# A change to a kernel

A Trainium2 kernel in Tile for eight cores. Each change is traced through the code before it is run; then its result is given, and at the end why.

## The inputs

From the reference program:

~~~python
kernel_name = 'mk_flamingo_gated_d1_seqx_r4_ec1fc5'
~~~

The reference program's inputs, by name, type and shape, before any split over the cores:

~~~text
x: bfloat16 [32, 256, 256]
ctx_1024: bfloat16 [32, 77, 256]
g_xattn: bfloat16 [1]
g_ffn: bfloat16 [1]
L0_xattn_ln_g: bfloat16 [256]
L0_xattn_ln_b: bfloat16 [256]
L0_xattn_w_in: bfloat16 [1024, 256]
L0_xattn_wp_w1: bfloat16 [128, 256]
L0_xattn_wp_b1: bfloat16 [128]
L0_xattn_wp_ln_g: bfloat16 [128]
L0_xattn_wp_ln_b: bfloat16 [128]
L0_xattn_wp_w2: bfloat16 [3, 128]
L0_xattn_wp_b2: bfloat16 [3]
L0_xattn_w_out: bfloat16 [256, 1024]
L0_xattn_b_out: bfloat16 [256]
L0_ffn_Wq: bfloat16 [256, 256]
L0_ffn_Wk: bfloat16 [256, 256]
L0_ffn_Wv: bfloat16 [256, 256]
L0_ffn_Wo: bfloat16 [256, 256]
L0_ffn_Wff: bfloat16 [256, 256]
~~~

## The kernel

This version passes the check below. Parts that the changes do not touch are left out, as marked.

~~~python
import contextlib
import numpy as np
import concourse.bass as bass
from concourse import mybir
from concourse.libnrt import (
    PhysicalAddress,
    get_dma_mask_from_physical,
    logical_to_physical_core_id,
)
BF = mybir.dt.bfloat16
F32 = mybir.dt.float32
I32 = mybir.dt.int32
ALU = mybir.AluOpType
ACT = mybir.ActivationFunctionType
AX = mybir.AxisListType
NB = 4
M = 77
H = 8
NTOK = 8192.0
NCTX = 32.0 * 77.0
CH = ("core_a", "core_b", "hbm")
def input_shard_spec():
    return {
        "x": (CH, None, None),
        "ctx_1024": (CH, None, None),
    }
# ... lines 27 to 55 left out
        engines = [e for e in range(16) if mask >> e & 1][:8]
# ... lines 57 to 64 left out
def kernel(tc, ins, outs):
    nc = tc.nc
    V, S, G, T = nc.vector, nc.scalar, nc.gpsimd, nc.tensor
# ... lines 68 to 70 left out
    with contextlib.ExitStack() as es:
# ... lines 72 to 74 left out
        psB = es.enter_context(tc.psum_pool(name="psB", bufs=4))
        dr = es.enter_context(tc.tile_pool(name="dr", bufs=1, space=bass.MemoryType.DRAM))
        def big():
            return psA.tile([128, 1024], F32, name="big")
        def mm():
            return psB.tile([128, 512], F32, name="mm")
        def st():
            return mm()
        def q4(name, shape, dt=BF):
            return wk.tile(shape, dt, name=name, tag="q4", bufs=14)
        gat = cp.tile([128, NB, 8, 512], BF, name="gat")
        g8 = cp.tile([128, 8, 2, 260], BF, name="g8")
# ... lines 87 to 94 left out
        xs = cp.tile([128, NB, 2, 256], BF, name="xs")
        ctab = cp.tile([128, 400], F32, name="ctabs")
        gb = cp.tile([128, 2, 256], BF, name="gb")
        cx = cp.tile([M, NB, 256], BF, name="cx")
# ... lines 99 to 104 left out
        win = q4("win", [128, H, 256])
# ... lines 106 to 108 left out
        gg = cp.tile([128, 2], BF, name="gg")
        G.dma_start(out=gg[:, 0:1], in_=ins["g_xattn"][:].partition_broadcast(128))
        G.dma_start(out=gg[:, 1:2], in_=ins["g_ffn"][:].partition_broadcast(128))
        w1 = cp.tile([128, 256], BF, name="w1")
        nc.sync.dma_start(out=w1[:], in_=ins["L0_xattn_wp_w1"][:, :])
        wqkv = cp.tile([128, 3, 2, 256], BF, name="wqkv")
        for i, n in enumerate(("Wq", "Wk", "Wv")):
            nc.sync.dma_start(out=wqkv[:, i], in_=ins["L0_ffn_" + n].rearrange("(k p) c -> p k c", k=2))
        wof = cp.tile([128, 2, 512], BF, name="wof")
        nc.sync.dma_start(out=wof[:, :, 0:256], in_=ins["L0_ffn_Wo"].rearrange("(k p) c -> p k c", k=2))
        wff = cp.tile([128, 2, 256], BF, name="wff")
        nc.sync.dma_start(out=wff[:], in_=ins["L0_ffn_Wff"].rearrange("(k p) c -> p k c", k=2))
        wpr = cp.tile([8, 3, 128], BF, name="wpr")
        for i, n in enumerate(("wp_b1", "wp_ln_g", "wp_ln_b")):
            nc.sync.dma_start(out=wpr[:, i], in_=ins["L0_xattn_" + n][:].partition_broadcast(8))
        w2 = cp.tile([8, 3, 128], BF, name="w2")
        nc.sync.dma_start(out=w2[:], in_=ins["L0_xattn_wp_w2"][:, :].partition_broadcast(8))
        b2 = cp.tile([8, 3], BF, name="b2")
        nc.sync.dma_start(out=b2[:], in_=ins["L0_xattn_wp_b2"][:].partition_broadcast(8))
        bo = cp.tile([128, 256], BF, name="bo")
        nc.sync.dma_start(out=bo[:], in_=ins["L0_xattn_b_out"][:].partition_broadcast(128))
        adummy = cp.tile([1, 2], F32, name="adummy")
        V.memset(adummy[:], 0.0)
        S.activation(adummy[:, 1:2], adummy[:, 0:1], ACT.Exp)
        cpow = cp.tile([128, 2, 32], F32, name="cpow")
        V.memset(cpow[:, 0], -0.5)
        V.memset(cpow[:, 1], 0.5)
        ones_b = cp.tile([128, 1], BF, name="ones_b")
        V.memset(ones_b[:], 1.0)
        mean_b = cp.tile([128, 1], BF, name="mean_b")
        V.memset(mean_b[:], 1.0 / 128.0)
        ones8 = cp.tile([8, 128], F32, name="ones8")
        V.memset(ones8[:], 1.0)
        y = cp.tile([128, NB * 2, 258], BF, name="y")
        G.memset(y[:, :, 256:258], 1.0)
        pay = cp.tile([128, 2, 260], BF, name="pay")
        G.memset(pay[:], 0.0)
        tg = cp.tile([128, 2], F32, name="tg")
        def rsqrt(o, i, col=0):
            p, n = o.shape[0], o.shape[1]
            G.tensor_tensor(o, i, cpow[0:p, col, 0:n], op=ALU.pow)
        def newton(o, i, tmp):
            y0, a, c = tmp
            V.tensor_scalar(a.bitcast(I32), i.bitcast(I32), 1, None, op0=ALU.logical_shift_right)
            V.tensor_scalar(y0.bitcast(I32), a.bitcast(I32), -1, 0x5F3759DF, op0=ALU.mult, op1=ALU.add)
            V.scalar_tensor_tensor(a, y0, -0.5, y0, op0=ALU.mult, op1=ALU.mult)
            V.tensor_tensor(c, a, i, op=ALU.mult)
            V.scalar_tensor_tensor(y0, c, 1.5, y0, op0=ALU.add, op1=ALU.mult)
            V.scalar_tensor_tensor(a, y0, -0.5, y0, op0=ALU.mult, op1=ALU.mult)
            V.tensor_tensor(c, a, i, op=ALU.mult)
            V.scalar_tensor_tensor(o, c, 1.5, y0, op0=ALU.add, op1=ALU.mult)
        def ln_stats(xin, ntile, rows, double, tagn):
            mv = wk.tile([128, 4, 2], F32, name="mv", tag=tagn + "mv")
            bs = wk.tile([128, 4, 6], F32, name="bs", tag=tagn + "bs")
            for t in range(ntile):
                V.bn_stats(bs[0:rows, t], xin[:, t, :])
            for t in range(ntile):
                V.bn_aggr(mv[0:rows, t], bs[0:rows, t])
            rs = wk.tile([128, 5, 4], F32, name="rs", tag=tagn + "rs")
            vv = rs[0:rows, 1, 0:ntile]
            if double:
                V.tensor_scalar(vv, mv[0:rows, 0:ntile, 1], 1.0 + 1e-5, 1e-10, op0=ALU.mult, op1=ALU.add)
            else:
                V.tensor_scalar(vv, mv[0:rows, 0:ntile, 1], 1e-5, None, op0=ALU.add)
            newton(rs[0:rows, 0, 0:ntile], vv, [rs[0:rows, k, 0:ntile] for k in (2, 3, 4)])
            return mv, rs[:, 0]
        def ln_apply(o, xin, ntile, rows, mv, rs):
            for t in range(ntile):
                V.tensor_scalar(o[:, t, :], xin[:, t, :], mv[0:rows, t, 0:1], rs[0:rows, t : t + 1], op0=ALU.subtract, op1=ALU.mult)
        def ln_apply_act(o, xin, ntile, rows, mv, rs, tagn):
            nb = wk.tile([128, 4], F32, name="nb", tag=tagn + "nb")
            V.scalar_tensor_tensor(nb[0:rows, 0:ntile], mv[0:rows, 0:ntile, 0], -1.0, rs[0:rows, 0:ntile], op0=ALU.mult, op1=ALU.mult)
            for t in range(ntile):
                S.activation(o[:, t, :], xin[:, t, :], ACT.Identity, scale=rs[0:rows, t : t + 1], bias=nb[0:rows, t : t + 1])
        fill = cp.tile([128, 512], BF, name="fill")
        V.memset(fill[:], 0.0)
        def warm(p, n):
            for _ in range(n):
                T.matmul(p[:, 0:512], fill[:, 0:128], fill[:], start=True, stop=True)
        def keep(n, pool=mm):
            warm(pool(), n)
        cb = cp.tile([128, 384], BF, name="cb")
        G.tensor_copy(cb[:], ctab[:, 0:384])
        ident = cb[:, 0:128]
        tmat = cb[:, 0:256]
        offd = cb[:, 256:384]
        e77, ones_f = (ctab[:, c : c + 1] for c in (387, 388))
        qmask, qone, kmask = ([ctab[:, c + e : c + e + 1] for e in range(2)] for c in (390, 392, 394))
        S.activation(tg[:], gg[:], ACT.Tanh)
        WT = cp.tile([128, 2, H, 2, 128], BF, name="WT")
        wT, wcT = WT[:, :, :, 0], WT[:, :, :, 1]
        wbar = cp.tile([128, 2, H], BF, name="wbar")
        def w_in_part(k, q, on_act):
            for c in range(2):
                h0 = 4 * q + 2 * c
                p = mm()
                for i in range(2):
                    T.matmul(p[:, i * 256 : i * 256 + 256], win[:, h0 + i, k * 128 : k * 128 + 128], tmat, start=True, stop=True)
                o = WT[:, k, h0 : h0 + 2].rearrange("p h s c -> p (h s c)")
                if on_act:
                    S.copy(o, p[:])
                else:
                    V.tensor_copy(o, p[:])
        yh = [q4("yh", [128, 4, 256]) for g in range(2)]
        yc = cp.tile([M, NB, 256], BF, name="yc")
        ych = q4("ych", [M, NB, 256])
        cps = big()
        warm(cps, 16)
        def y_scale(g):
            yb = y[:, 4 * g : 4 * g + 4, 0:256]
            V.tensor_tensor(yh[g][:], yh[g][:], gb[:, 0:1, :].to_broadcast([128, 4, 256]), op=ALU.mult)
            V.tensor_tensor(yb, yh[g][:], gb[:, 1:2, :].to_broadcast([128, 4, 256]), op=ALU.add)
        def cov(g):
            for t in range(4 * g, 4 * g + 4):
                for mh in range(2):
                    T.matmul(cps[:, mh * 512 : mh * 512 + 257], y[:, t, mh * 128 : mh * 128 + 128], y[:, t, 0:257], start=(t == 0), stop=(t == 7))
        csq = cp.tile([M, 4, NB], F32, name="csq")
        nbc = cp.tile([M, 2, NB], F32, name="nbc")
        with tc.high_priority():
            xg = [xs[:, 2 * g : 2 * g + 2].rearrange("p b j d -> p (b j) d") for g in range(2)]
            for b in range(NB):
                scc = wk.tile([M, 256], BF, name="scc")
                S.activation(scc[:], cx[:, b], ACT.Square, accum_out=csq[:, 0, b : b + 1])
                scc = wk.tile([M, 256], BF, name="scc")
                S.activation(scc[:], cx[:, b], ACT.Copy, accum_out=csq[:, 1, b : b + 1])
            mv0 = ln_stats(xg[0], 4, 128, True, "l1")
            ln_apply(yh[0], xg[0], 4, 128, *mv0)
            mv1 = ln_stats(xg[1], 4, 128, True, "l1")
            ln_apply_act(yh[1], xg[1], 4, 128, *mv1, "l1")
            V.scalar_tensor_tensor(csq[:, 2], csq[:, 1], 1.0 / 65536.0, csq[:, 1], op0=ALU.mult, op1=ALU.mult)
            V.scalar_tensor_tensor(csq[:, 2], csq[:, 0], 1.0 / 256.0, csq[:, 2], op0=ALU.mult, op1=ALU.subtract)
            V.tensor_scalar(csq[:, 2], csq[:, 2], 0.0, 1e-5, op0=ALU.max, op1=ALU.add)
            rsqrt(nbc[:, 0], csq[:, 2])
            y_scale(0)
            cov(0)
            V.scalar_tensor_tensor(nbc[:, 1], csq[:, 1], -1.0 / 256.0, nbc[:, 0], op0=ALU.mult, op1=ALU.mult)
            for b in range(NB):
                S.activation(ych[:, b], cx[:, b], ACT.Identity, scale=nbc[:, 0, b : b + 1], bias=nbc[:, 1, b : b + 1])
            y_scale(1)
            cov(1)
            V.tensor_tensor(ych[:], ych[:], gb[0:M, 0:1, :].to_broadcast([M, NB, 256]), op=ALU.mult)
            V.tensor_tensor(yc[:], ych[:], gb[0:M, 1:2, :].to_broadcast([M, NB, 256]), op=ALU.add)
            ps = st()
            for k in range(2):
                for b in range(NB):
                    T.matmul(ps[:, k : k + 1], yc[:, b, k * 128 : k * 128 + 128], ones_b[0:M], start=(b == 0), stop=(b == NB - 1))
            S.copy(pay[:, :, 0:257], cps[:].rearrange("p (a b) -> p a b", a=2)[:, :, 0:257])
            S.copy(pay[:, :, 257], ps[:, 0:2])
            inc = cc.remote_dma_broadcast_einops(
                g8[:].rearrange("p r a b -> p r (a b)"), pay[:].rearrange("p a b -> p (a b)"), remote_sem=cc.sems[0], repeat="R p f -> S p R f"
            )
            cc.wait_inc(cc.sems[0], inc, acquire=[g8[:]])
        for k in range(2):
            for q in range(2):
                w_in_part(k, q, True)
        ps = st()
        for k in range(2):
            for h in range(H):
                T.matmul(ps[:, k * 8 + h : k * 8 + h + 1], win[:, h, k * 128 : k * 128 + 128], mean_b[:], start=True, stop=True)
        S.copy(wbar[:].rearrange("p k h -> p (k h)"), ps[:, 0:16])
        def y_transposed(b):
            yT = wk.tile([128, 2, 256], BF, name="yT", bufs=4)
            p = psB.tile([128, 2, 256], BF, name="trp2", tag="mm")
            for k in range(2):
                for j in range(2):
                    T.transpose(p[:, k, j * 128 : j * 128 + 128], y[:, 2 * b + j, k * 128 : k * 128 + 128], ident)
            V.tensor_copy(yT[:], p[:])
            return yT
        yTs = [y_transposed(0), y_transposed(1)]
        ycT = cp.tile([128, 2, NB, M], BF, name="ycT")
        ycp = psB.tile([128, 2, NB, 128], BF, name="ycp", tag="mm")
        for b in range(NB):
            for k in range(2):
                T.transpose(ycp[:, k, b, 0:M], yc[:, b, k * 128 : k * 128 + 128], ident[0:M, 0:M])
        V.tensor_copy(ycT[:], ycp[:, :, :, 0:M])
        def head_stats(ps, n, outs_inv, outs_ratio, tagn):
            sq = wk.tile([128, 128], F32, name="hsq", tag=tagn + "a", bufs=1)
            V.tensor_copy(sq[:, 0 : 2 * n], ps[:, 0 : 2 * n])
            t = wk.tile([128, 5, 64], F32, name="hst", tag=tagn + "b", bufs=1)
            t0, t1, y0, a, c = (t[:, k, 0:n] for k in range(5))
            i, mu = sq[:, 0:n], sq[:, n : 2 * n]
            V.tensor_scalar(a.bitcast(I32), i.bitcast(I32), 1, None, op0=ALU.logical_shift_right)
            V.tensor_tensor(t0, mu, mu, op=ALU.mult)
            V.tensor_scalar(y0.bitcast(I32), a.bitcast(I32), -1, 0x5F3759DF, op0=ALU.mult, op1=ALU.add)
            V.scalar_tensor_tensor(t0, t0, -128.0, i, op0=ALU.mult, op1=ALU.add)
            V.scalar_tensor_tensor(a, y0, -0.5, y0, op0=ALU.mult, op1=ALU.mult)
            V.tensor_scalar(t0, t0, 1.0 / 127.0, 0.0, op0=ALU.mult, op1=ALU.max)
            V.tensor_tensor(c, a, i, op=ALU.mult)
            V.tensor_scalar(t1, t0, 1.0, None, op0=ALU.add)
            V.scalar_tensor_tensor(y0, c, 1.5, y0, op0=ALU.add, op1=ALU.mult)
            V.reciprocal(t1, t1)
            V.scalar_tensor_tensor(a, y0, -0.5, y0, op0=ALU.mult, op1=ALU.mult)
            V.tensor_scalar(t0, t0, 1.0, 2.0, op0=ALU.min, op1=ALU.mult)
            V.tensor_tensor(c, a, i, op=ALU.mult)
            for o, lo, hi, rows in outs_inv:
                V.scalar_tensor_tensor(o, c[0:rows, lo:hi], 1.5, y0[0:rows, lo:hi], op0=ALU.add, op1=ALU.mult)
            for o, lo, hi, rows in outs_ratio:
                V.tensor_tensor(o, t0[0:rows, lo:hi], t1[0:rows, lo:hi], op=ALU.mult)
        fq, sqqs, mix, rqd = {}, {}, {}, {}
        def query(b, q, sq_on_act):
            if q == 0:
                fq[b] = q4("fq", [128, H, 256])
                sqqs[b] = q4("sqq", [128, H, 256])
            for c in range(2):
                h0 = q * 4 + c * 2
                f, s = fq[b][:, h0 : h0 + 2, :], sqqs[b][:, h0 : h0 + 2, :]
                p = mm()
                for i in range(2):
                    for k in range(2):
                        T.matmul(p[:, i * 256 : i * 256 + 256], wT[:, k, h0 + i], yTs[b][:, k], start=(k == 0), stop=(k == 1))
                S.copy(f.rearrange("p h n -> p (h n)"), p[:])
                V.tensor_tensor(s, f, f, op=ALU.mult)
        def query_norms(ps, b, n):
            c0 = (b % 2) * 16
            for j in range(2):
                for h in range(H):
                    c = c0 + h * 2 + j
                    T.matmul(ps[:, c : c + 1], sqqs[b][:, h, j * 128 : j * 128 + 128], ones_b[:], start=True, stop=True)
                for k in range(2):
                    T.matmul(ps[:, n + c0 : n + c0 + 16].rearrange("p (h j) -> p j h", j=2)[:, j], yTs[b][:, k, j * 128 : j * 128 + 128], wbar[:, k], start=(k == 0), stop=(k == 1))
        def query_rows(rr, g):
            pt = psB.tile([64, 128], BF, name="rrp", tag="mm")
            T.transpose(pt[:], rr[:], ident)
            rT = wk.tile([64, 128], BF, name="rT")
            V.tensor_copy(rT[:], pt[:])
            d = None
            if g == 1:
                d = dr.tile([64, 128], BF, name="rqd")
                nc.sync.dma_start(out=d[:, :], in_=rT[:])
            for i in range(2):
                b = 2 * g + i
                mix[b] = q4("mix", [78, H, 256])
                nc.sync.dma_start(out=mix[b][77:78].rearrange("o h (j n) -> o (h j) n", j=2), in_=rT[32 + 16 * i : 48 + 16 * i, :])
                rqd[b] = q4("rqb", [M, H, 256])
                if g == 1:
                    nc.sync.dma_start(out=rqd[b][:], in_=d[16 * i : 16 * i + 16, :].flatten().rearrange("(h n) -> h n", h=H).partition_broadcast(M))
                    continue
                for h0 in range(0, H, 2):
                    r = mm()
                    for k in range(4):
                        c = i * 16 + h0 * 2 + k
                        T.matmul(r[0:M, k * 128 : k * 128 + 128], ident[0:64, c : c + 1].to_broadcast([64, M]), rT[:], start=True, stop=True)
                    S.copy(rqd[b][:, h0 : h0 + 2].rearrange("p h n -> p (h n)"), r[0:M, :])
        fkT = cp.tile([128, H, NB, 78], BF, name="fkT")
        sqks = []
        def keys(hp):
            p = big()
            for i in range(2):
                for k in range(2):
                    T.matmul(p[:, i * 512 : i * 512 + NB * M], wT[:, k, 2 * hp + i], ycT[:, k].rearrange("p b m -> p (b m)"), start=(k == 0), stop=(k == 1))
            S.copy(
                fkT[:, 2 * hp : 2 * hp + 2, :, 0:M],
                p[:].rearrange("p (i c) -> p i c", i=2)[:, :, 0 : NB * M].rearrange("p i (b m) -> p i b m", b=NB),
            )
            if hp % 2 == 1:
                s = q4("sqk", [128, H // 2, NB, M])
                sl = fkT[:, 2 * hp - 2 : 2 * hp + 2, :, 0:M]
                V.tensor_tensor(s[:], sl, sl, op=ALU.mult)
                sqks.append(s)
        rkA = cp.tile([78, 32], F32, name="rkA")
        G.memset(rkA[:], 0.0)
        kr = cp.tile([M, 32], BF, name="kr")
        def key_norms(ps):
            for b in range(NB):
                for h in range(H):
                    c = 32 + b * 8 + h
                    T.matmul(ps[0:M, c : c + 1], sqks[h // 4][:, h % 4, b], ones_b[:], start=True, stop=True)
            for b in range(NB):
                for k in range(2):
                    T.matmul(ps[0:M, 96 + b * 8 : 104 + b * 8], ycT[:, k, b], wbar[:, k], start=(k == 0), stop=(k == 1))
        def first_stats(ps):
            rr = wk.tile([128, 64], BF, name="rr")
            head_stats(
                ps, 64, [(rr[:, 0:32], 0, 32, 128), (rkA[0:M, :], 32, 64, M)], [(rr[:, 32:64], 0, 32, 128), (kr[:], 32, 64, M)], "hs"
            )
            return rr
        def second_stats(ps):
            rr = wk.tile([128, 64], BF, name="rr")
            head_stats(ps, 32, [(rr[:, 0:32], 0, 32, 128)], [(rr[:, 32:64], 0, 32, 128)], "hs")
            return rr
        def key_sums():
            ps = st()
            for k in range(2):
                for b in range(NB):
                    T.matmul(ps[:, k * 32 + b * 8 : k * 32 + b * 8 + 8], yc[:, b, k * 128 : k * 128 + 128], kr[:, b * 8 : b * 8 + 8], start=True, stop=True)
            us = cp.tile([128, 2, NB, H], BF, name="us")
            S.copy(us[:].rearrange("p k b h -> p (k b h)"), ps[:, 0:64])
            return us
        def key_rows(us):
            ps = st()
            for h in range(H):
                for k in range(2):
                    T.matmul(ps[:, h * 4 : h * 4 + 4], wT[:, k, h], us[:, k, :, h], start=(k == 0), stop=(k == 1))
            S.copy(fkT[:, :, :, 77], ps[:, 0:32].rearrange("p (h b) -> p h b", h=H))
        woT = cp.tile([128, H, 256], BF, name="woT")
        w1T = cp.tile([128, 2, 128], BF, name="w1T")
        def w_out_part(o, q):
            p = psB.tile([128, 4, 128], BF, name="trp", tag="mm")
            for i in range(4):
                h = q * 4 + i
                T.transpose(p[:, i], wout[:, o, h * 128 : h * 128 + 128], ident)
            S.copy(woT[:, q * 4 : q * 4 + 4, o * 128 : o * 128 + 128], p[:])
        def w1_part():
            p = psB.tile([128, 4, 128], BF, name="trp", tag="mm")
            for k in range(2):
                T.transpose(p[:, k], w1[:, k * 128 : k * 128 + 128], ident)
            S.copy(w1T[:], p[:, 0:2])
        def wff_part():
            wo_T = cp.tile([128, 2, 256], BF, name="wo_T")
            p = psB.tile([128, 4, 128], BF, name="trp", tag="mm")
            for r in range(2):
                for c in range(2):
                    T.transpose(p[:, c * 2 + r], wof[:, r, c * 128 : c * 128 + 128], ident)
            S.copy(wo_T[:], p[:].rearrange("p (c r) f -> p c (r f)", c=2))
            p = mm()
            for r in range(2):
                for c in range(2):
                    T.matmul(p[:, r * 256 : r * 256 + 256], wo_T[:, c, r * 128 : r * 128 + 128], wff[:, c], start=(c == 0), stop=(c == 1))
            S.copy(wof[:, :, 256:512], p[:].rearrange("p (r f) -> p r f", r=2))
        cs = cp.tile([128, 2, 260], BF, name="cs")
        qkg = cp.tile([128, 2, H], BF, name="qkg")
        h1 = cp.tile([8, 128], F32, name="h1")
        hbs = cp.tile([8, 6], F32, name="hbs")
        hmv = cp.tile([8, 4], F32, name="hmv")
        l3 = cp.tile([8, 3, 128], F32, name="l3")
        lg = cp.tile([8, 4], F32, name="lg")
        we = cp.tile([8, 8], F32, name="we")
        aw = cp.tile([8, 2], F32, name="aw")
        dA = cp.tile([8, 2, 8], F32, name="dA")
        ab = cp.tile([78, 2, 8], F32, name="ab")
        sc = cp.tile([78, NB, 8], F32, name="sc")
        pq = cp.tile([128, H], F32, name="pq")
        ss = cp.tile([8, 2], F32, name="ss")
        dec = cp.tile([8, 1], F32, name="dec")
        def covariance_sum():
            csum = big()
            for a in range(2):
                for r in range(8):
                    T.matmul(csum[:, a * 512 : a * 512 + 260], ident, g8[:, r, a], start=(r == 0), stop=(r == 7))
            S.copy(cs[:], csum[:].rearrange("p (a b) -> p a b", a=2)[:, :, 0:260])
        def global_means():
            ps = st()
            for h in range(H):
                for k in range(2):
                    T.matmul(ps[:, 2 * h : 2 + 2 * h], wT[:, k, h], cs[:, k, 256:258], start=(k == 0), stop=(k == 1))
            V.tensor_scalar(qkg[:, 0], ps[:, 0:16].rearrange("p (h c) -> p c h", c=2)[:, 0], 1.0 / NTOK, None, op0=ALU.mult)
            V.tensor_scalar(qkg[:, 1], ps[:, 0:16].rearrange("p (h c) -> p c h", c=2)[:, 1], 1.0 / NCTX, None, op0=ALU.mult)
            ps = st()
            for k in range(2):
                T.matmul(ps[0:8, 0:128], qkg[:, k], w1T[:, k], start=(k == 0), stop=(k == 1))
            V.tensor_tensor(h1[:], ps[0:8, 0:128], wpr[:, 0], op=ALU.add)
        cw = q4("cw", [128, 2, 1024])
        fm = q4("fm", [128, 2, H, 128])
        def corr_left(mh):
            p = big()
            for c in range(2):
                for k in range(2):
                    T.matmul(p[:, c * 512 : c * 512 + 512].rearrange("p (h d) -> p h d", h=4), cs[:, k, mh * 128 : mh * 128 + 128], wcT[:, k, c * 4 : c * 4 + 4], start=(k == 0), stop=(k == 1))
            S.copy(cw[:, mh], p[:])
        def corr_right():
            p = big()
            for h in range(H):
                for k in range(2):
                    T.matmul(p[:, h * 128 : h * 128 + 128], wcT[:, k, h], cw[:, k, h * 128 : h * 128 + 128], start=(k == 0), stop=(k == 1))
            V.scalar_tensor_tensor(fm[:, 0], p[:].rearrange("p (h d) -> p h d", h=H), 1.0 / NTOK, offd.unsqueeze(1).to_broadcast([128, H, 128]), op0=ALU.mult, op1=ALU.mult)
            V.tensor_tensor(fm[:, 1], fm[:, 0], fm[:, 0], op=ALU.mult)
        def corr_norm():
            ps = st()
            for h in range(H):
                T.matmul(ps[:, h : h + 1], fm[:, 1, h], ones_b[:], start=True, stop=True)
            V.tensor_copy(pq[:], ps[:, 0:8])
            ps = st()
            T.matmul(ps[0:8, 0:1], pq[:], ones_f, start=True, stop=True)
            V.tensor_copy(ss[:, 0:1], ps[0:8, 0:1])
            rsqrt(ss[:, 1:2], ss[:, 0:1], 1)
            S.activation(dec[:], ss[:, 1:2], ACT.Exp, scale=-5.0 / 16384.0)
        def mlp_steps():
            yield V.bn_stats(hbs[:], h1[:])
            yield V.bn_aggr(hmv[:, 0:2], hbs[:])
            yield V.tensor_scalar(hmv[:, 2:3], hmv[:, 1:2], 1e-5, None, op0=ALU.add)
            rsqrt(hmv[:, 3:4], hmv[:, 2:3])
            yield
            yield V.tensor_scalar(h1[:], h1[:], hmv[:, 0:1], hmv[:, 3:4], op0=ALU.subtract, op1=ALU.mult)
            yield V.tensor_tensor(h1[:], h1[:], wpr[:, 1], op=ALU.mult)
            yield V.tensor_tensor(h1[:], h1[:], wpr[:, 2], op=ALU.add)
            yield V.scalar_tensor_tensor(l3[:], h1[:].unsqueeze(1).to_broadcast([8, 3, 128]), 0.0, w2[:], op0=ALU.max, op1=ALU.mult)
            yield V.tensor_reduce(lg[:, 0:3], l3[:], axis=AX.X, op=ALU.add)
            yield V.tensor_tensor(lg[:, 0:3], lg[:, 0:3], b2[:], op=ALU.add)
            yield V.tensor_reduce(lg[:, 3:4], lg[:, 0:3], axis=AX.X, op=ALU.max, negate=True)
            S.activation(we[:, 0:3], lg[:, 0:3], ACT.Exp, bias=lg[:, 3:4], accum_out=we[:, 3:4])
            yield
            yield V.reciprocal(we[:, 4:5], we[:, 3:4])
            yield V.tensor_tensor(we[:, 4:5], we[:, 4:5], tg[0:8, 0:1], op=ALU.mult)
        def head_scales():
            V.scalar_tensor_tensor(aw[:, 0:1], we[:, 1:2], dec[:], we[:, 0:1], op0=ALU.mult, op1=ALU.add)
            V.tensor_copy(aw[:, 1:2], we[:, 2:3])
            V.tensor_scalar(aw[:], aw[:], we[:, 4:5], None, op0=ALU.mult)
            for c in range(2):
                V.tensor_scalar(dA[:, c], ctab[0:8, 0:8], aw[:, c : c + 1], None, op0=ALU.mult)
            ps = st()
            T.matmul(ps[:, 0:16], ones8[:], dA[:].rearrange("p a b -> p (a b)"), start=True, stop=True)
            V.tensor_copy(ab[:].rearrange("p a b -> p (a b)"), ps[0:78, 0:16])
            V.tensor_tensor(sc[:], rkA[:].rearrange("p (b h) -> p b h", b=NB), ab[:, 0:1, :].to_broadcast([78, NB, 8]), op=ALU.mult)
            V.scalar_tensor_tensor(sc[:], ab[:, 1:2, :].to_broadcast([78, NB, 8]), e77[0:78], sc[:], op0=ALU.mult, op1=ALU.add)
        def similarity(b, q):
            for c in range(2):
                p = mm()
                h0 = q * 4 + c * 2
                for i in range(2):
                    T.matmul(p[0:M, i * 256 : i * 256 + 256], fkT[:, h0 + i, b, 0:M], fq[b][:, h0 + i], start=True, stop=True)
                V.tensor_tensor(mix[b][0:M, h0 : h0 + 2].rearrange("p h n -> p (h n)"), p[0:M, :], rqd[b][:, h0 : h0 + 2].rearrange("p h n -> p (h n)"), op=ALU.mult)
        vz = [cp.tile([128, 2, 16, 32], BF, name=f"vz{i}") for i in range(2)]
        G.tensor_scalar(bo[:], bo[:], tg[:, 0:1], None, op0=ALU.mult)
        for b in range(NB):
            G.tensor_tensor(xs[:, b], xs[:, b], bo[:].unsqueeze(1).to_broadcast([128, 2, 256]), op=ALU.add)
        for i in range(2):
            G.memset(vz[i][:], 0.0)
        w1_part()
        with tc.high_priority(400):
            covariance_sum()
            corr_left(0)
            corr_left(1)
            global_means()
            corr_right()
            corr_norm()
            for _ in mlp_steps():
                pass
        for hp in range(4):
            keys(hp)
        query(0, 0, False)
        query(0, 1, False)
        query(1, 0, False)
        query(1, 1, False)
        qn0 = mm()
        V.memset(qn0[:, 0:128], 0.0)
        key_norms(qn0)
        query_norms(qn0, 0, 64)
        query_norms(qn0, 1, 64)
        rr0 = first_stats(qn0)
        query_rows(rr0, 0)
        us = key_sums()
        with tc.high_priority(200):
            head_scales()
        key_rows(us)
# ... lines 553 to 559 left out
        def second_half():
            qn1 = mm()
            query_norms(qn1, 2, 32)
            query_norms(qn1, 3, 32)
            query_rows(second_stats(qn1), 1)
        x1s, xls, xlTs, qTs, kTs, vvs, vws = {}, {}, {}, {}, {}, {}, {}
        def attend_values(b, q):
            if q == 0:
                vws[b] = q4("vw", [78, H, 256])
            for c in range(2):
                p = mm()
                h0 = q * 4 + c * 2
                for i in range(2):
                    T.matmul(p[0:78, i * 256 : i * 256 + 256], fkT[:, h0 + i, b], woT[:, h0 + i], start=True, stop=True)
                for i in range(2):
                    S.activation(vws[b][:, h0 + i], p[0:78, i * 256 : i * 256 + 256], ACT.Copy, scale=sc[:, b, h0 + i : h0 + i + 1])
        pos, x1st = {}, {}
        def attend_out(b, j):
            vw = vws[b]
            if j == 0:
                pos[b] = mm()
            for h in range(H):
                T.matmul(pos[b][:, j * 256 : j * 256 + 256], mix[b][:, h, j * 128 : j * 128 + 128], vw[:, h], start=(h == 0), stop=(h == H - 1))
        def residual(b):
            x1 = cp.tile([128, 2, 256], BF, name=f"x1_{b}")
            V.tensor_tensor(x1[:], pos[b][:].rearrange("p (j d) -> p j d", j=2), xs[:, b], op=ALU.add)
            x1s[b] = x1
            xls[b] = ln_stats(x1, 2, 128, False, "l2")
        def attend_norm(b):
            xl = wk.tile([128, 2, 256], BF, name="xl")
            ln_apply(xl, x1s[b], 2, 128, *xls[b])
            xlTs[b] = xl
        def attend_transposed(b):
            xl = xlTs[b]
            xlT = wk.tile([128, 2, 256], BF, name="xlT")
            p = psB.tile([128, 2, 256], BF, name="trp2", tag="mm")
            for k in range(2):
                for j in range(2):
                    T.transpose(p[:, k, j * 128 : j * 128 + 128], xl[:, j, k * 128 : k * 128 + 128], ident)
            S.copy(xlT[:], p[:])
            xlTs[b] = xlT
        prj = {}
        def project_mm(b, i):
            xlT = xlTs[b]
            p = prj[b, i] = mm()
            for m in range(2):
                for k in range(2):
                    if i < 2:
                        T.matmul(p[:, m * 256 : m * 256 + 256], wqkv[:, i, k, m * 128 : m * 128 + 128], xlT[:, k], start=(k == 0), stop=(k == 1))
                    else:
                        T.matmul(p[:, m * 256 : m * 256 + 256], xlT[:, k, m * 128 : m * 128 + 128], wqkv[:, 2, k], start=(k == 0), stop=(k == 1))
        def project_out(b, i):
            p = prj[b, i]
            if i == 2:
                vvs[b] = cp.tile([128, 2, 256], BF, name=f"vv{b}")
                S.copy(vvs[b][:].rearrange("p j n -> p (j n)"), p[:])
                return
            dst = (qTs, kTs)[i][b] = cp.tile([128, 2, 2, 256], BF, name=f"{'qk'[i]}T{b}")
# ... lines 618 to 638 left out
        def exps(b, m, e):
            et = Es[b, m, e] = q4("E", [128, 4, 2, 256])
            for g in range(2):
                S.activation(et[:, 2 * g : 2 * g + 2].rearrange("p i k n -> p (i k n)"), scs[b, m, e, g][:], ACT.Exp)
        def fold(b, m, e):
            if e == 0:
                t1s[b, m] = wk.tile([128, 2, 8, 128], BF, name="t1")
            ev = Es[b, m, e][:].rearrange("p i k n -> p (i k) n")
            V.tensor_tensor(t1s[b, m][:, e], ev[:, :, 0:128], ev[:, :, 128:256], op=ALU.add)
        prs = {}
        rsums = cp.tile([128, NB, 2, 16], F32, name="rsums")
        good = cp.tile([128, NB], F32, name="good")
        flags = cp.tile([1, NB], I32, name="flags")
        def check(b0, b1):
            n = (b1 - b0) * 32
            rs = rsums[:, b0:b1].rearrange("p b m g -> p (b m g)")
            ok = wk.tile([128, 3 * 32], F32, name="ok")
            V.tensor_scalar(ok[:, 0:n], rs, 1e-30, None, op0=ALU.is_gt)
            V.scalar_tensor_tensor(ok[:, 0:n], rs, 1e30, ok[:, 0:n], op0=ALU.is_lt, op1=ALU.mult, accum_out=good[:, b0 : b0 + 1])
            p = mm()
            T.matmul(p[0:1, 0:1], good[:, b0 : b0 + 1], ones_f, start=True, stop=True)
            V.tensor_scalar(flags[:, b0 : b0 + 1], p[0:1, 0:1], 128.0 * n - 0.5, None, op0=ALU.is_lt)
        def guarded(b0, b1):
# ... lines 662 to 667 left out
            for b in range(b0, b1):
                with tc.If(flag != 0, preferred_fallthrough_block=False):
                    for m in range(2):
                        for e in range(2):
                            scores(b, m, e)
                            et = Es[b, m, e] = ef[e]
                            for g in range(2):
                                p = scs[b, m, e, g][:].rearrange("p (c n) -> p c n", n=256)
                                nm = wk.tile([128, 4], F32, name="nm", bufs=1)
# ... lines 677 to 691 left out
        def row_sums(b, m):
            t1 = t1s[b, m][:].rearrange("p e g n -> p (e g) n")
            pr = prs[b, m] = mm()
            for c in range(4):
                T.matmul(pr[:], ident, t1[:, :, c * 32 : c * 32 + 32], start=(c == 0), stop=(c == 3))
        def values(b, m):
# ... lines 698 to 701 left out
            rm = wk.tile([128, 2, 4, 2], F32, name="rin")
# ... lines 703 to 725 left out
        gdummy = cp.tile([1, 1], F32, name="gdummy")
        def ffn_in(b, zt=None):
            zTs[b] = zt if zt is not None else wk.tile([128, 2, 256], BF, name="zT")
            V.tensor_copy(zTs[b][:, :, :].rearrange("p m n -> p (m n)"), pzs[b][:])
        def ffn_mm(b, j):
            p = pws[b, j] = pws[b, j] if (b, j) in pws and b == 3 else mm()
            for m in range(2):
                T.matmul(p[:], zTs[b][:, m, j * 128 : j * 128 + 128], wof[:, m], start=(m == 0), stop=(m == 1))
        def ffn_norms(b, j):
            if b not in r1s:
                r1 = wk.tile([128, 4, 2], F32, name="r1", bufs=4)
                nsq = wk.tile([128, 2, 2], F32, name="nsq", bufs=4)
                r1s[b] = (r1, nsq)
                wzs[b] = wk.tile([128, 2, 256], BF, name="wz", bufs=4)
            for c in range(2):
                scr = wk.tile([128, 256], BF, name="scr")
                S.activation(scr[:], pws[b, j][:, c * 256 : c * 256 + 256], ACT.Square, accum_out=r1s[b][1][:, c, j : j + 1])
        def ffn_keep(b, j):
            V.tensor_copy(wzs[b][:, j], pws[b, j][:, 256:512])
        def ffn_scale(b):
            r1, nsq = r1s[b]
            V.tensor_scalar(r1[:, 0], nsq[:, 0], 1e-24, 1e-24, op0=ALU.max, op1=ALU.mult)
            V.scalar_tensor_tensor(r1[:, 0], r1[:, 0], 1e-37, nsq[:, 1], op0=ALU.max, op1=ALU.max)
            rsqrt(r1[:, 1], r1[:, 0])
        def table_of_gelu(src):
            S.activation(gdummy[:], src, ACT.Gelu)
        def ffn_gelu(b):
            r1, _ = r1s[b]
            x2 = x1s[b]
            for j in range(2):
                ge = wk.tile([128, 256], BF, name="ge")
                w = wzs[b][:, j] if b < 3 else pws[b, j][:, 256:512]
                S.activation(ge[:], w, ACT.Gelu, scale=r1[:, 1, j : j + 1])
                V.scalar_tensor_tensor(x2[:, j], ge[:], tg[:, 1:2], x1s[b][:, j], op0=ALU.mult, op1=ALU.add)
        def deliver(b):
            x2 = x1s[b]
            _send_to_rank0(
                tc, cc, lambda r, b=b: gat[:, b, r], x2[:].rearrange("p j d -> p (j d)"), cc.sems[1 + b], (gat[:, b], 7 * 8)
            )
            with tc.If(pid == 0):
                nc.sync.dma_start(out=out[b].rearrange("(p j) d -> p (j d)", j=2), in_=x2[:].rearrange("p j d -> p (j d)"))
                nc.sync.dma_start(
                    out=out.rearrange("(r c) (p j) d -> c p r (j d)", c=NB, j=2)[b][:, 1:8], in_=gat[:, b, 1:8]
                )
        slots = {}
        def at(t, f, *args):
            slots.setdefault(t, []).append((f, args))
        s0 = [9, 13, 17, 21]
        p0 = [0, 2, 6, 10]
# ... lines 775 to 786 left out
        at(0, similarity, 1, 1)
        at(0, lambda: yTs.append(y_transposed(2)))
        at(0, lambda: yTs.append(y_transposed(3)))
        at(0, query, 2, 0, True)
        at(1, query, 2, 1, True)
        at(2, query, 3, 0, True)
        at(2, query, 3, 1, True)
        at(2, second_half)
        for b in (2, 3):
            at(p0[b] - 3, similarity, b, 0)
# ... lines 797 to 840 left out
~~~

## The check

Each version is built for the chip and then run in the instruction-level simulator with its race detector on. The run must end, and the outputs must be finite and agree with the reference within bounds. A version can fail by a data race, a semaphore race, a deadlock, NaN or inf, wrong values, a read of memory that it has not written, or a refusal by the build. The simulator fills memory that was never written with NaN and refuses most reads of bytes that still belong to an earlier tile. Tile gives a tile its slot at its first write; tiles of one tag take their slots in the order in which the code first writes them, while other ready work may be reordered; a deadlock over slots is found when the kernel is built.

## Change 1, to the kernel above

~~~diff
--- before.py
+++ after.py
@@ -194,21 +194,19 @@
         offd = cb[:, 256:384]
         e77, ones_f = (ctab[:, c : c + 1] for c in (387, 388))
         qmask, qone, kmask = ([ctab[:, c + e : c + e + 1] for e in range(2)] for c in (390, 392, 394))
-        S.activation(tg[:], gg[:], ACT.Tanh)
         WT = cp.tile([128, 2, H, 2, 128], BF, name="WT")
         wT, wcT = WT[:, :, :, 0], WT[:, :, :, 1]
         wbar = cp.tile([128, 2, H], BF, name="wbar")
-        def w_in_part(k, q, on_act):
+        win_ps = []
+        def w_in_mm(i):
+            k, h0 = i // 4, 2 * (i % 4)
+            p = mm()
+            win_ps.append(p)
             for c in range(2):
-                h0 = 4 * q + 2 * c
-                p = mm()
-                for i in range(2):
-                    T.matmul(p[:, i * 256 : i * 256 + 256], win[:, h0 + i, k * 128 : k * 128 + 128], tmat, start=True, stop=True)
-                o = WT[:, k, h0 : h0 + 2].rearrange("p h s c -> p (h s c)")
-                if on_act:
-                    S.copy(o, p[:])
-                else:
-                    V.tensor_copy(o, p[:])
+                T.matmul(p[:, c * 256 : c * 256 + 256], win[:, h0 + c, k * 128 : k * 128 + 128], tmat, start=True, stop=True)
+        def w_in_out(i):
+            k, h0 = i // 4, 2 * (i % 4)
+            S.copy(WT[:, k, h0 : h0 + 2].rearrange("p h s c -> p (h s c)"), win_ps[i][:])
         yh = [q4("yh", [128, 4, 256]) for g in range(2)]
         yc = cp.tile([M, NB, 256], BF, name="yc")
         ych = q4("ych", [M, NB, 256])
@@ -224,30 +222,25 @@
                     T.matmul(cps[:, mh * 512 : mh * 512 + 257], y[:, t, mh * 128 : mh * 128 + 128], y[:, t, 0:257], start=(t == 0), stop=(t == 7))
         csq = cp.tile([M, 4, NB], F32, name="csq")
         nbc = cp.tile([M, 2, NB], F32, name="nbc")
-        with tc.high_priority():
-            xg = [xs[:, 2 * g : 2 * g + 2].rearrange("p b j d -> p (b j) d") for g in range(2)]
+        xgs = [xs[:, 2 * g : 2 * g + 2].rearrange("p b j d -> p (b j) d") for g in range(2)]
+        def ctx_sums():
             for b in range(NB):
                 scc = wk.tile([M, 256], BF, name="scc")
                 S.activation(scc[:], cx[:, b], ACT.Square, accum_out=csq[:, 0, b : b + 1])
                 scc = wk.tile([M, 256], BF, name="scc")
                 S.activation(scc[:], cx[:, b], ACT.Copy, accum_out=csq[:, 1, b : b + 1])
-            mv0 = ln_stats(xg[0], 4, 128, True, "l1")
-            ln_apply(yh[0], xg[0], 4, 128, *mv0)
-            mv1 = ln_stats(xg[1], 4, 128, True, "l1")
-            ln_apply_act(yh[1], xg[1], 4, 128, *mv1, "l1")
+        def ctx_stats():
             V.scalar_tensor_tensor(csq[:, 2], csq[:, 1], 1.0 / 65536.0, csq[:, 1], op0=ALU.mult, op1=ALU.mult)
             V.scalar_tensor_tensor(csq[:, 2], csq[:, 0], 1.0 / 256.0, csq[:, 2], op0=ALU.mult, op1=ALU.subtract)
             V.tensor_scalar(csq[:, 2], csq[:, 2], 0.0, 1e-5, op0=ALU.max, op1=ALU.add)
             rsqrt(nbc[:, 0], csq[:, 2])
-            y_scale(0)
-            cov(0)
-            V.scalar_tensor_tensor(nbc[:, 1], csq[:, 1], -1.0 / 256.0, nbc[:, 0], op0=ALU.mult, op1=ALU.mult)
+        def ctx_apply():
             for b in range(NB):
                 S.activation(ych[:, b], cx[:, b], ACT.Identity, scale=nbc[:, 0, b : b + 1], bias=nbc[:, 1, b : b + 1])
-            y_scale(1)
-            cov(1)
+        def ctx_scale():
             V.tensor_tensor(ych[:], ych[:], gb[0:M, 0:1, :].to_broadcast([M, NB, 256]), op=ALU.mult)
             V.tensor_tensor(yc[:], ych[:], gb[0:M, 1:2, :].to_broadcast([M, NB, 256]), op=ALU.add)
+        def send_sums():
             ps = st()
             for k in range(2):
                 for b in range(NB):
@@ -258,14 +251,12 @@
                 g8[:].rearrange("p r a b -> p r (a b)"), pay[:].rearrange("p a b -> p (a b)"), remote_sem=cc.sems[0], repeat="R p f -> S p R f"
             )
             cc.wait_inc(cc.sems[0], inc, acquire=[g8[:]])
-        for k in range(2):
-            for q in range(2):
-                w_in_part(k, q, True)
-        ps = st()
-        for k in range(2):
-            for h in range(H):
-                T.matmul(ps[:, k * 8 + h : k * 8 + h + 1], win[:, h, k * 128 : k * 128 + 128], mean_b[:], start=True, stop=True)
-        S.copy(wbar[:].rearrange("p k h -> p (k h)"), ps[:, 0:16])
+        def w_in_means():
+            ps = st()
+            for k in range(2):
+                for h in range(H):
+                    T.matmul(ps[:, k * 8 + h : k * 8 + h + 1], win[:, h, k * 128 : k * 128 + 128], mean_b[:], start=True, stop=True)
+            S.copy(wbar[:].rearrange("p k h -> p (k h)"), ps[:, 0:16])
         def y_transposed(b):
             yT = wk.tile([128, 2, 256], BF, name="yT", bufs=4)
             p = psB.tile([128, 2, 256], BF, name="trp2", tag="mm")
@@ -274,13 +265,14 @@
                     T.transpose(p[:, k, j * 128 : j * 128 + 128], y[:, 2 * b + j, k * 128 : k * 128 + 128], ident)
             V.tensor_copy(yT[:], p[:])
             return yT
-        yTs = [y_transposed(0), y_transposed(1)]
+        yTs = []
         ycT = cp.tile([128, 2, NB, M], BF, name="ycT")
-        ycp = psB.tile([128, 2, NB, 128], BF, name="ycp", tag="mm")
-        for b in range(NB):
-            for k in range(2):
-                T.transpose(ycp[:, k, b, 0:M], yc[:, b, k * 128 : k * 128 + 128], ident[0:M, 0:M])
-        V.tensor_copy(ycT[:], ycp[:, :, :, 0:M])
+        def ctx_transposed():
+            ycp = psB.tile([128, 2, NB, 128], BF, name="ycp", tag="mm")
+            for b in range(NB):
+                for k in range(2):
+                    T.transpose(ycp[:, k, b, 0:M], yc[:, b, k * 128 : k * 128 + 128], ident[0:M, 0:M])
+            V.tensor_copy(ycT[:], ycp[:, :, :, 0:M])
         def head_stats(ps, n, outs_inv, outs_ratio, tagn):
             sq = wk.tile([128, 128], F32, name="hsq", tag=tagn + "a", bufs=1)
             V.tensor_copy(sq[:, 0 : 2 * n], ps[:, 0 : 2 * n])
@@ -305,19 +297,23 @@
             for o, lo, hi, rows in outs_ratio:
                 V.tensor_tensor(o, t0[0:rows, lo:hi], t1[0:rows, lo:hi], op=ALU.mult)
         fq, sqqs, mix, rqd = {}, {}, {}, {}
-        def query(b, q, sq_on_act):
-            if q == 0:
+        def query_mm(b, c):
+            h0 = c * 2
+            if c == 0:
                 fq[b] = q4("fq", [128, H, 256])
                 sqqs[b] = q4("sqq", [128, H, 256])
-            for c in range(2):
-                h0 = q * 4 + c * 2
-                f, s = fq[b][:, h0 : h0 + 2, :], sqqs[b][:, h0 : h0 + 2, :]
-                p = mm()
-                for i in range(2):
-                    for k in range(2):
-                        T.matmul(p[:, i * 256 : i * 256 + 256], wT[:, k, h0 + i], yTs[b][:, k], start=(k == 0), stop=(k == 1))
-                S.copy(f.rearrange("p h n -> p (h n)"), p[:])
-                V.tensor_tensor(s, f, f, op=ALU.mult)
+            p = mm()
+            for i in range(2):
+                for k in range(2):
+                    T.matmul(p[:, i * 256 : i * 256 + 256], wT[:, k, h0 + i], yTs[b][:, k], start=(k == 0), stop=(k == 1))
+            S.copy(fq[b][:, h0 : h0 + 2, :].rearrange("p h n -> p (h n)"), p[:])
+        def query_sq(b, c):
+            f, q = fq[b][:, 2 * c : 2 * c + 2, :], sqqs[b][:, 2 * c : 2 * c + 2, :]
+            V.tensor_tensor(q, f, f, op=ALU.mult)
+        def query(b, q):
+            for c in (2 * q, 2 * q + 1):
+                query_mm(b, c)
+                query_sq(b, c)
         def query_norms(ps, b, n):
             c0 = (b % 2) * 16
             for j in range(2):
@@ -360,11 +356,11 @@
                 fkT[:, 2 * hp : 2 * hp + 2, :, 0:M],
                 p[:].rearrange("p (i c) -> p i c", i=2)[:, :, 0 : NB * M].rearrange("p i (b m) -> p i b m", b=NB),
             )
-            if hp % 2 == 1:
-                s = q4("sqk", [128, H // 2, NB, M])
-                sl = fkT[:, 2 * hp - 2 : 2 * hp + 2, :, 0:M]
-                V.tensor_tensor(s[:], sl, sl, op=ALU.mult)
-                sqks.append(s)
+        def keys_sq(q):
+            s = q4("sqk", [128, H // 2, NB, M])
+            sl = fkT[:, 4 * q : 4 * q + 4, :, 0:M]
+            V.tensor_tensor(s[:], sl, sl, op=ALU.mult)
+            sqks.append(s)
         rkA = cp.tile([78, 32], F32, name="rkA")
         G.memset(rkA[:], 0.0)
         kr = cp.tile([M, 32], BF, name="kr")
@@ -445,7 +441,7 @@
             for a in range(2):
                 for r in range(8):
                     T.matmul(csum[:, a * 512 : a * 512 + 260], ident, g8[:, r, a], start=(r == 0), stop=(r == 7))
-            S.copy(cs[:], csum[:].rearrange("p (a b) -> p a b", a=2)[:, :, 0:260])
+            V.tensor_copy(cs[:], csum[:].rearrange("p (a b) -> p a b", a=2)[:, :, 0:260])
         def global_means():
             ps = st()
             for h in range(H):
@@ -459,19 +455,25 @@
             V.tensor_tensor(h1[:], ps[0:8, 0:128], wpr[:, 0], op=ALU.add)
         cw = q4("cw", [128, 2, 1024])
         fm = q4("fm", [128, 2, H, 128])
-        def corr_left(mh):
-            p = big()
-            for c in range(2):
-                for k in range(2):
-                    T.matmul(p[:, c * 512 : c * 512 + 512].rearrange("p (h d) -> p h d", h=4), cs[:, k, mh * 128 : mh * 128 + 128], wcT[:, k, c * 4 : c * 4 + 4], start=(k == 0), stop=(k == 1))
-            S.copy(cw[:, mh], p[:])
-        def corr_right():
-            p = big()
-            for h in range(H):
-                for k in range(2):
-                    T.matmul(p[:, h * 128 : h * 128 + 128], wcT[:, k, h], cw[:, k, h * 128 : h * 128 + 128], start=(k == 0), stop=(k == 1))
-            V.scalar_tensor_tensor(fm[:, 0], p[:].rearrange("p (h d) -> p h d", h=H), 1.0 / NTOK, offd.unsqueeze(1).to_broadcast([128, H, 128]), op0=ALU.mult, op1=ALU.mult)
-            V.tensor_tensor(fm[:, 1], fm[:, 0], fm[:, 0], op=ALU.mult)
+        def corr_left(c):
+            for mh in range(2):
+                p = mm()
+                for k in range(2):
+                    T.matmul(p[:].rearrange("p (h d) -> p h d", h=4), cs[:, k, mh * 128 : mh * 128 + 128], wcT[:, k, c * 4 : c * 4 + 4], start=(k == 0), stop=(k == 1))
+                o = cw[:, mh, c * 512 : c * 512 + 512]
+                if mh == 0:
+                    S.copy(o, p[:])
+                else:
+                    V.tensor_copy(o, p[:])
+        def corr_right(c):
+            p = mm()
+            for i in range(4):
+                h = 4 * c + i
+                for k in range(2):
+                    T.matmul(p[:, i * 128 : i * 128 + 128], wcT[:, k, h], cw[:, k, h * 128 : h * 128 + 128], start=(k == 0), stop=(k == 1))
+            f0, f1 = (fm[:, k, 4 * c : 4 * c + 4] for k in range(2))
+            V.scalar_tensor_tensor(f0, p[:].rearrange("p (h d) -> p h d", h=4), 1.0 / NTOK, offd.unsqueeze(1).to_broadcast([128, 4, 128]), op0=ALU.mult, op1=ALU.mult)
+            V.tensor_tensor(f1, f0, f0, op=ALU.mult)
         def corr_norm():
             ps = st()
             for h in range(H):
@@ -523,28 +525,71 @@
             G.tensor_tensor(xs[:, b], xs[:, b], bo[:].unsqueeze(1).to_broadcast([128, 2, 256]), op=ALU.add)
         for i in range(2):
             G.memset(vz[i][:], 0.0)
-        w1_part()
-        with tc.high_priority(400):
+        ET = mybir.EngineType
+        with tc.manual_schedule(engines={ET.PE, ET.Activation, ET.DVE}):
+            ctx_sums()
+            S.activation(tg[:], gg[:], ACT.Tanh)
+            mv0 = ln_stats(xgs[0], 4, 128, True, "l1")
+            ln_apply(yh[0], xgs[0], 4, 128, *mv0)
+            mv1 = ln_stats(xgs[1], 4, 128, True, "l1")
+            for i in range(4):
+                w_in_mm(i)
+            w_in_out(0)
+            w_in_out(1)
+            ln_apply_act(yh[1][:, 2:4], xgs[1][:, 2:4], 2, 128, mv1[0][:, 2:4], mv1[1][:, 2:4], "l1")
+            ctx_stats()
+            ln_apply(yh[1], xgs[1], 2, 128, *mv1)
+            y_scale(0)
+            cov(0)
+            V.scalar_tensor_tensor(nbc[:, 1], csq[:, 1], -1.0 / 256.0, nbc[:, 0], op0=ALU.mult, op1=ALU.mult)
+            ctx_apply()
+            y_scale(1)
+            cov(1)
+            w_in_out(2)
+            ctx_scale()
+            send_sums()
+            w_in_out(3)
+            for i in range(4, 8):
+                w_in_mm(i)
+                w_in_out(i)
+            yTs.append(y_transposed(0))
+            yTs.append(y_transposed(1))
+            ctx_transposed()
+            w_in_means()
+            w1_part()
+            for hp in range(4):
+                keys(hp)
+            keys_sq(0)
+            query_mm(0, 0)
+            query_mm(0, 1)
+            keys_sq(1)
             covariance_sum()
+            query_sq(0, 0)
+            query_mm(0, 2)
+            query_mm(0, 3)
             corr_left(0)
+            query_sq(0, 1)
             corr_left(1)
+            query_mm(1, 0)
+            corr_right(0)
             global_means()
-            corr_right()
-            corr_norm()
+            corr_right(1)
+            query_mm(1, 1)
             for _ in mlp_steps():
                 pass
-        for hp in range(4):
-            keys(hp)
-        query(0, 0, False)
-        query(0, 1, False)
-        query(1, 0, False)
-        query(1, 1, False)
-        qn0 = mm()
-        V.memset(qn0[:, 0:128], 0.0)
-        key_norms(qn0)
-        query_norms(qn0, 0, 64)
-        query_norms(qn0, 1, 64)
-        rr0 = first_stats(qn0)
+            corr_norm()
+            query_sq(0, 2)
+            query_sq(0, 3)
+            query_mm(1, 2)
+            query_mm(1, 3)
+            for c in range(4):
+                query_sq(1, c)
+            qn0 = mm()
+            V.memset(qn0[:, 0:128], 0.0)
+            key_norms(qn0)
+            query_norms(qn0, 0, 64)
+            query_norms(qn0, 1, 64)
+            rr0 = first_stats(qn0)
         query_rows(rr0, 0)
         us = key_sums()
         with tc.high_priority(200):
@@ -787,10 +832,10 @@
         at(0, similarity, 1, 1)
         at(0, lambda: yTs.append(y_transposed(2)))
         at(0, lambda: yTs.append(y_transposed(3)))
-        at(0, query, 2, 0, True)
-        at(1, query, 2, 1, True)
-        at(2, query, 3, 0, True)
-        at(2, query, 3, 1, True)
+        at(0, query, 2, 0)
+        at(1, query, 2, 1)
+        at(2, query, 3, 0)
+        at(2, query, 3, 1)
         at(2, second_half)
         for b in (2, 3):
             at(p0[b] - 3, similarity, b, 0)
~~~

### Trace

1. The diff, hunk by hunk.
 - Hunk 1 removes `S.activation(tg[:], gg[:], ACT.Tanh)` from the setup. It splits `w_in_part` into `w_in_mm(i)` and `w_in_out(i)`, eight PSUM tiles of tag `mm` (psB, 4 slots).
 - Hunk 2 turns the high-priority block into functions: `ctx_sums`, `ctx_stats`, `ctx_apply`, `ctx_scale`, `send_sums`. They touch `csq`, `nbc`, `ych`, `yc`, `pay`, `g8`, `cc.sems[0]`.
 - Hunks 3 and 4 wrap the wbar means and the ctx transposes in functions and empty `yTs`.
 - Hunk 5 splits `query` into `query_mm` and `query_sq`. Hunk 6 splits out `keys_sq`.
 - Hunk 7 moves the `cs` copy to VectorE. Hunk 8 halves `corr_left` and `corr_right` and moves them from `big()` to `mm()`.
 - Hunk 9 adds `tc.manual_schedule` over PE, Activation and DVE, and calls everything there, the Tanh included.
 - Hunk 10 drops the last argument of four `query` calls.

2. `w_in_mm(i)`: k = i // 4, h0 = 2 * (i % 4). i=0 gives k 0, heads 0-1; i=3 gives k 0, heads 6-7; i=4 gives k 1, heads 0-1; i=7 gives k 1, heads 6-7. All 16 (k, head) pairs are covered once. Each matmul writes 256 fp32 columns and two fill one 2 KiB bank, which the copy to `WT[:, k, h0 : h0 + 2]` (2*2*128 = 512) matches.

3. Slots of tag `mm` in the ordered block: do four held tiles starve a later one? `w_in_mm(0..3)` take slots 0-3. `w_in_out(0)` and `w_in_out(1)` free slots 0 and 1 before `cov(0)`, which writes `cps` in psA. `send_sums` takes slot 0 through `st()`. `w_in_out(2)` stands before it and `w_in_out(3)` after it, and `w_in_mm(4)` takes slot 1, already freed. `w_in_mm(5)` takes slot 2 and `w_in_mm(6)` slot 0, which the copies in `send_sums` release before `w_in_out(3)` releases slot 3. Every PE wait points at an Activation instruction placed earlier, so this order has no cycle.

4. Split normalisation of group 1: `ln_apply_act(yh[1][:, 2:4], xgs[1][:, 2:4], 2, 128, mv1[0][:, 2:4], mv1[1][:, 2:4], "l1")` handles t = 2, 3. `mv1[1]` is `rs[:, 0]`, shape [128, 4], so its slice is [128, 2], and `nb[:, 0:2]` is written before it is read. `ln_apply(yh[1], xgs[1], 2, ...)` covers t = 0, 1. All four rows of `yh[1]` are written before `y_scale(1)`.

5. Correlation halves: `corr_left(c)` writes `cw[:, mh, c*512 : c*512+512]` for mh 0 and 1. `corr_right(0)` reads columns 0..511, written by `corr_left(0)`; `corr_right(1)` reads 512..1023, written by `corr_left(1)`, issued earlier. `fm` is filled for heads 0-3 and 4-7 before `corr_norm`. VectorE reads PSUM with one PSUM operand in each, which is legal.

6. Keys and queries: `keys_sq(0)` reads `fkT` heads 0-3, written by `keys(0)` and `keys(1)`; `keys_sq(1)` reads heads 4-7. `query_mm(b, 0)` creates `fq[b]` and `sqqs[b]` before either is used. `query_sq(1, c)` for c = 0..3 comes after `query_mm(1, 3)`. The four calls with three arguments match the new signature.

7. The moved Tanh: who writes `tg` before its first read? The tile is made by `tg = cp.tile([128, 2], F32, name="tg")`. Its only printed write is now `S.activation(tg[:], gg[:], ACT.Tanh)` inside the `manual_schedule` block, after `ctx_sums()`. The readers in the code are `mlp_steps` (`tg[0:8, 0:1]`), `ffn_gelu` (`tg[:, 1:2]`), and `G.tensor_scalar(bo[:], bo[:], tg[:, 0:1], None, op0=ALU.mult)`.
 That last line stands beside `vz`, just above the context lines of hunk 9. The diff leaves it in place, so it is traced before `with tc.manual_schedule(...)`. In the passing kernel the Tanh stood far earlier.
 The marked omissions lie before `tg` is created or after the block (553 onward), so none can hold an earlier write.

8. Could the dependence tracker still order the Tanh before this read? Tile derives RAW, WAR and WAW from the order in which accesses are traced. With the read traced first, the edge between them is a WAR: the Tanh must wait for the GpSimd read. The order is therefore fixed the wrong way on every schedule. The manual ordering of PE, Activation and DVE does not include GpSimd and cannot reverse the edge.
 So the GpSimd instruction takes its per-partition scalar from bytes of `tg` that no instruction has written. A tile gets its slot at its first write, and this one is read before it has any.

9. The same place has a second effect. `G.tensor_tensor(xs[:, b], xs[:, b], bo[:]...)` for b = 0..3 is also traced before the block. `ln_stats(xgs[0], ...)` and `ln_apply(yh[0], xgs[0], ...)` then read `xs`. In the old order the layer norm read the raw input and the bias was added afterwards, for the residual. Now the adds precede those reads as RAW, so the norm would see x plus gated bias. Even with a valid `tg`, values would be changed.

10. Remaining: `covariance_sum` reads `g8` after `cc.wait_inc(..., acquire=[g8[:]])` in `send_sums`, earlier in the block. GpSimd's `rsqrt(nbc[:, 0], csq[:, 2])` precedes `send_sums` through data, so the wait cannot stand in front of its own producer. `ycT` and `wbar` are written by `ctx_transposed` and `w_in_means` before `keys` and `key_norms`. These close.

11. Weighing: the unwritten read of `tg[:, 0:1]` by the `bo` scaling is certain and comes first. The early change of `xs` is certain too but lies downstream. A builder that stumbles over a tile read without a slot could report it as a deadlock or a refusal, and the fill could surface as NaN; the nature of the fault is a read of memory never written. The forecast is a failure of that kind.

Verdict before the run: it reads memory that it has not written, or goes out of bounds (chance of passing: 3 in 100).

### Result

The version read memory that it had not written, or went out of bounds.

~~~text
concourse.bass_interp.WorkerFailure: Worker process crashed during simulation: 1 (exit code 1), 2 (exit code 1), 4 (exit code 1), 5 (exit code 1), 6 (exit code 1), 7 (exit code 1), 8 (exit code 1)
Worker 1 raised RuntimeError: Attempt to read data for sbuf tensor tg_168 (id: 30) accessed memory that's uninitialized
(The other workers' errors are in this exception's `raised`, and on stderr.)
~~~

## Why change 1 failed

Another version passed the same check. Against the failing version:

~~~diff
--- before.py
+++ after.py
@@ -520,9 +520,6 @@
                     T.matmul(p[0:M, i * 256 : i * 256 + 256], fkT[:, h0 + i, b, 0:M], fq[b][:, h0 + i], start=True, stop=True)
                 V.tensor_tensor(mix[b][0:M, h0 : h0 + 2].rearrange("p h n -> p (h n)"), p[0:M, :], rqd[b][:, h0 : h0 + 2].rearrange("p h n -> p (h n)"), op=ALU.mult)
         vz = [cp.tile([128, 2, 16, 32], BF, name=f"vz{i}") for i in range(2)]
-        G.tensor_scalar(bo[:], bo[:], tg[:, 0:1], None, op0=ALU.mult)
-        for b in range(NB):
-            G.tensor_tensor(xs[:, b], xs[:, b], bo[:].unsqueeze(1).to_broadcast([128, 2, 256]), op=ALU.add)
         for i in range(2):
             G.memset(vz[i][:], 0.0)
         ET = mybir.EngineType
@@ -590,6 +587,9 @@
             query_norms(qn0, 0, 64)
             query_norms(qn0, 1, 64)
             rr0 = first_stats(qn0)
+        G.tensor_scalar(bo[:], bo[:], tg[:, 0:1], None, op0=ALU.mult)
+        for b in range(NB):
+            G.tensor_tensor(xs[:, b], xs[:, b], bo[:].unsqueeze(1).to_broadcast([128, 2, 256]), op=ALU.add)
         query_rows(rr0, 0)
         us = key_sums()
         with tc.high_priority(200):
~~~

The change moves `S.activation(tg[:], gg[:], ACT.Tanh)`, the only printed write of `tg`, from the setup into the `tc.manual_schedule` block, after `ctx_sums()`. It leaves `G.tensor_scalar(bo[:], bo[:], tg[:, 0:1], None, op0=ALU.mult)` in front of that block. Dependencies follow the order in which the code issues accesses, so the read comes first and the Tanh becomes a later overwrite. GpSimd therefore takes its scalar from bytes that nothing has written. The message names this tensor: `tg_168`, "accessed memory that's uninitialized". It names no instruction, but this read is the only printed one ahead of the write.

The repair puts the `bo` scaling and the four `xs` additions after the block. That is a cure: the read now follows the Tanh, and the additions again follow the `ln_stats` and `ln_apply` reads of `xs`.

The rule is the checker's, as the message states it; the order comes from the code. A chip would be harmed as well (not run): `bo` would be scaled by leftover bytes, and the additions would change `xs` before the layer norm reads it, so the code itself gives wrong values.

The trace in hindsight. Step 7 decided it: the read of `tg` stands before its only printed write, and step 8 correctly made the Tanh wait for that read. Step 9 found a second real fault, the bias added to `xs` before the layer norm; the passing version does not have it, since the same diff moves those lines. Step 3 is incomplete, since its slot walk stops at `w_in_mm(6)`, and its sentence that every PE wait points at an Activation instruction is false: `cov(0)` waits for VectorE's `y_scale(0)`, and the `mm` tiles of `y_transposed` are released by a VectorE copy. Its conclusion holds, since the passing version keeps the same order inside the block. Step 10's order of `wait_inc` and `covariance_sum` agrees with the passing version. Step 11's alternative reports, deadlock, refusal or NaN, are settled by the message as not what occurred. Step 6 miscounts: the four scheduled `query` calls pass two arguments, not three, and two is what `query(b, q)` takes. Step 10's argument from GpSimd's `rsqrt` is not needed, because `cc.wait_inc` as called here holds no engine; the later accesses to `g8` wait for the count.

To carry over. When a write is moved into a later ordered block, find every reader that stays in front of the block, on engines outside it too, and check in-place updates there against reads that moved along with the write.
